# A change to a kernel

A Trainium2 kernel in raw Bass. Each change is traced through the code before it is run; then its result is given, and at the end why.

## The inputs

From the reference program:

~~~python
kernel_name = 'mk_lm_tower_d2_tok_ids1024_r4_63945b'
~~~

The reference program's inputs, by name, type and shape:

~~~text
x: int32 [16, 128]
L0_tok_domain_map: int32 [50257]
L0_tok_emb_table: float32 [50257, 256]
L0_tok_W_exp: float32 [8, 32, 256]
L0_tok_W_proj: float32 [8, 256, 32]
L0_attn_W_dq: float32 [128, 256]
L0_attn_W_uq: float32 [256, 128]
L0_attn_W_dkv: float32 [128, 256]
L0_attn_W_uk: float32 [256, 128]
L0_attn_W_uv: float32 [256, 128]
L0_attn_W_o: float32 [256, 256]
L0_ffn_gate_w: float32 [256, 8]
L0_ffn_gate_b: float32 [8]
L0_ffn_expert_w: float32 [8, 256, 256]
L0_ffn_expert_b: float32 [8, 256]
L1_attn_conv_w: float32 [256, 4]
L1_attn_in_w: float32 [64, 256]
L1_attn_in_b: float32 [64]
L1_attn_dt_w: float32 [16, 256]
L1_attn_dt_b: float32 [16]
L1_attn_tr_w: float32 [64, 16]
L1_attn_out_w: float32 [256, 64]
L1_attn_out_b: float32 [256]
L1_ffn_w_gate: float32 [704, 256]
L1_ffn_w_up: float32 [704, 256]
L1_ffn_w_down: float32 [256, 704]
~~~

## The kernel

This version passes the check below. Parts that the changes do not touch are left out, as marked.

~~~python
import concourse.bass as bass
from concourse import mybir
from contextlib import ExitStack
F32 = mybir.dt.float32
BF16 = mybir.dt.bfloat16
I32 = mybir.dt.int32
ALU = mybir.AluOpType
ACT = mybir.ActivationFunctionType
AX = mybir.AxisListType
SEQS = 16
T = 128
D = 256
KD = D // 128
# ... lines 14 to 19 left out
QUARTERS = 4
# ... lines 21 to 23 left out
STATE = 64
RANK = 16
TAPS = 4
INNER = 704
KI = 6
BLOCK = 16
# ... lines 30 to 32 left out
PAIRS = SEQS // 2
EXPONENT_BITS = 0x7F800000
HALF_BIT = 0x00400000
MAGIC = float(2 ** 22)
WEIGHT_ROUNDINGS = 2
TIE_DOWN = 1.0 + 2.0 ** -22
def tower(nc, ids, domain_map, emb_table, w_expand, w_project, w_dq, w_uqT, w_dq_rows, w_dkv,
          w_uq, w_uk, w_uv, w_oT, gate_w, gate_b, expert_w, expert_b, conv_w, in_wT, in_b, dt_wT,
          dt_b, tr_wT, out_wT, out_b, w_gate, w_up, w_down, out):
    ctx = ExitStack()
    with ctx:
        def sb(name, shape, dt=F32):
            return ctx.enter_context(nc.sbuf_tensor(name, shape, dt))
        def sem(name):
            return ctx.enter_context(nc.semaphore(name))
        def sems(name, count):
            return [sem(f"{name}{k}") for k in range(count)]
        hidden = sb("hidden", [T, SEQS, D])
# ... lines 51 to 55 left out
        ident = sb("ident", [128, 128])
# ... lines 57 to 79 left out
        outw_sb = sb("outw_sb", [STATE + 1, D])
# ... lines 81 to 84 left out
        wguT = sb("wguT", [128, KD, 2 * INNER])
        wdT = sb("wdT", [128, KI, D])
# ... lines 87 to 122 left out
        proj_all = sb("proj_all", [STATE, T, SEQS])
        delta_all = sb("delta_all", [STATE, T + 1, SEQS])
        drive = probs[0:STATE, 0].rearrange("p h q -> p (h q)").rearrange("p (t s) -> p t s", s=SEQS)
        gated_all = probs[0:STATE, 1].rearrange("p h q -> p (h q)").rearrange("p (t s) -> p t s", s=SEQS)
        u_half = sb("u_half", [STATE, SEQS])
        u_tanh = sb("u_tanh", [STATE, SEQS])
        stT = sb("stT", [STATE + 1, 2, T])
        xa, xmag, xq, xqT = n2_tok, y_tok, n3_tok, n2T
        xsc = sb("xsc", [T, 2, 3, D // BLOCK])
        sil, hm = (wgu_tmp[:].rearrange("p k n -> p (k n)")[:, c * 2 * INNER:(c + 1) * 2 * INNER]
                   .rearrange("p (u n) -> p u n", u=2) for c in (0, 1))
        hmag, hq = (wgu_mag[:].rearrange("p k n -> p (k n)")[:, c * 2 * INNER:(c + 1) * 2 * INNER]
                    .rearrange("p (u n) -> p u n", u=2) for c in (0, 1))
        hqT = probsT[:].rearrange("p u h q -> p (u h) q")[:, 0:2 * KI, :].rearrange("p (u k) q -> p u k q", u=2)
# ... lines 137 to 145 stand in the diff
        gathered = sem("gathered")
        stored = sems("stored", 2)
        pool_set = sem("pool_set")
        masks_set = sem("masks_set")
        dve_set = sem("dve_set")
        route_step = sem("route_step")
        prep_pe = sem("prep_pe")
        prep_copied = sem("prep_copied")
        wt_pe = sem("wt_pe")
        wt_copied = sem("wt_copied")
        base_copied = sem("base_copied")
        baseT_done, xT_ready = sem("baseT_done"), sem("xT_ready")
        expand_done, masked = sem("expand_done"), sem("masked")
        maskT_done, eT_ready = sem("maskT_done"), sem("eT_ready")
        proj_done, h1_done = sem("proj_done"), sem("h1_done")
        ln_stats, ln_aggr = sems("ln_stats", 4), sems("ln_aggr", 4)
        ln_eps, ln_rstd, ln_norm = sems("ln_eps", 4), sems("ln_rstd", 4), sems("ln_norm", 4)
        xnT_done, nT_ready = sem("xnT_done"), sem("nT_ready")
        lat_done, lat_ready = sem("lat_done"), sem("lat_ready")
        q_done, q_ready = sem("q_done"), sem("q_ready")
        k_done, k_ready = sem("k_done"), sem("k_ready")
        v_done, v_ready = sem("v_done"), sem("v_ready")
        s_done, s_max, p_ready = sems("s_done", 4), sems("s_max", 4), sems("p_ready", 4)
        pt_done, pt_ready = sems("pt_done", 4), sems("pt_ready", 4)
        y_done, y_rsum, y_scaled, h2_done = sem("y_done"), sem("y_rsum"), sem("y_scaled"), sem("h2_done")
        xn2T_done, n2T_ready = sem("xn2T_done"), sem("n2T_ready")
        gate_done, gate_max, gate_exp = sem("gate_done"), sem("gate_max"), sem("gate_exp")
        gate_step = sems("gate_step", 5)
        w_ready = sem("w_ready")
        wT_done, wT_ready, bias_done = sem("wT_done"), sem("wT_ready"), sem("bias_done")
        moe_done, moe_read = sems("moe_done", 4), sems("moe_read", 4)
        mix_step = sems("mix_step", 2)
        h3_done = sem("h3_done")
        xn3T_done, n3T_ready = sem("xn3T_done"), sem("n3T_ready")
        in_done, p_stored, dt_ready = sem("in_done"), sem("p_stored"), sem("dt_ready")
        delta_done, d_stored = sem("delta_done"), sem("d_stored")
        scan_step = sem("scan_step")
        tanh_done, gated_done, u_ready = sem("tanh_done"), sem("gated_done"), sem("u_ready")
# ... lines 184 to 190 stand in the diff
        block = ctx.enter_context(nc.Block())
        def wait(eng, s, value):
            if isinstance(value, int) and value <= 0:
                return
            eng.wait_ge(s, value)
        def wait_apart(eng, s, value):
            if not isinstance(value, int):
                eng.wait_ge(s, 1)
            eng.wait_ge(s, value)
        def counts(eng, i):
# ... lines 201 to 206 stand in the diff
            if isinstance(i, int):
                return tensor[:, 2 * i + u, :]
            return tensor[:, bass.ds(2 * i + u, 1), :].rearrange("p s d -> p (s d)")
        def over_pairs(eng, body):
            body(-1, front=True, back=False)
            body(0, front=True, back=True)
            with eng.Fori(1, PAIRS - 1) as i:
                body(i, front=True, back=True)
            body(PAIRS - 1, front=False, back=True)
        a_loads = [
# ... lines 217 to 248 left out
        def _(sp):
            sp.dma_start(ids_sb[:], ids).then_inc(ids_loaded, 16)
            for dst, src in b_loads:
                sp.dma_start(dst, src).then_inc(b_weights, 16)
            for dst, src in a_loads:
                sp.dma_start(dst, src).then_inc(a_weights, 16)
            with sp.Fori(0, PAIRS) as i:
                for u in (0, 1):
                    sp.wait_ge(res_ready, 2 * i + u + 1)
                    sp.dma_start(out[bass.ds(2 * i + u, 1), :, :].rearrange("b p n -> p (b n)"),
                                 res[:, u, :]).then_inc(stored[u], 16)
            for u in (0, 1):
                sp.wait_ge(stored[u], 16 * PAIRS)
        @block.gpsimd
        def _(pool):
# ... lines 264 to 271 left out
            pool.memset(ident[:], 1.0).then_inc(pool_set, 1)
# ... lines 273 to 279 left out
            pool.affine_select(out=ident[:], in_=ident[:], compare_op=ALU.is_equal, fill=0.0, base=0,
# ... lines 281 to 285 left out
            pool.wait_ge(gathered, 32 * SEQS)
            def rstd_of(k, u, n):
                pool.wait_ge(ln_aggr[k], n)
                pool.tensor_tensor(rstd[:, k, u, :], meanvar[:, k, u, 1:2], ln_eps_col[:],
                                   ALU.add).then_inc(ln_eps[k], 1)
                pool.wait_ge(ln_eps[k], n)
                pool.tensor_tensor(rstd[:, k, u, :], rstd[:, k, u, :], minus_half[:],
                                   ALU.pow).then_inc(ln_rstd[k], 1)
            def body(i, front, back):
                before, n = counts(pool, i) if back else (None, None)
                fbefore, fn = counts(pool, i + 1) if front else (None, None)
                for u in (0, 1):
                    if front:
                        wait(pool, baseT_done, fbefore)
                        pool.tensor_copy(x_tok[:, u, :], seq(hidden, i + 1, u)).then_inc(base_copied, 1)
                if back:
                    rstd_of(1, 0, n[0])
                if front:
                    rstd_of(0, 0, fn[0])
                    rstd_of(0, 1, fn[1])
                if back:
                    rstd_of(1, 1, n[1])
                    rstd_of(2, 0, n[0])
# ... lines 309 to 332 stand in the diff
            pe.wait_ge(a_weights, 16 * len(a_loads))
            for k in range(KD):
                last = mm(pfront[0][:, 0:LATENT], wuq_sb[:, k, :], wuk_sb[:, k, :],
                          start=(k == 0), stop=(k == KD - 1))
            last.then_inc(prep_pe, 1)
            for k in range(KD):
                last = mm(pback[0][:, 0:D], wuv_sb[:, k, :], woT_sb[:, k, :],
                          start=(k == 0), stop=(k == KD - 1))
            last.then_inc(prep_pe, 1)
            pe.wait_ge(prep_copied, 1)
            mm(pfront[1][:, 0:D], uk_prod[:], wdqr_sb[:], start=True, stop=True).then_inc(prep_pe, 1)
            pe.wait_ge(masks_set, 3)
            def transposes(bank, src, rows=T, chunks=KD):
                for k in range(chunks):
                    last = nc.tensor.transpose(bank[:, k * 128:k * 128 + rows], src[:, k * 128:(k + 1) * 128],
                                               ident[:])
                return last
            def body(i, front, back):
                before, n = counts(pe, i) if back else (None, None)
                fbefore, fn = counts(pe, i + 1) if front else (None, None)
                def scores(u):
                    for g in range(QUARTERS):
                        if u == 0:
                            wait(pe, moe_read[g], before)
# ... lines 357 to 368 left out
                def attend(u):
# ... lines 370 to 379 left out
                    def values_quarter(g):
                        pe.wait_ge(pt_ready[g], n[u])
                        if g == 0:
                            pe.wait_ge(v_ready, n[u])
                            wait(pe, d_stored, before)
# ... lines 385 to 396 left out
                def gate(u):
                    pe.wait_ge(ln_norm[1], n[u])
                    transposes(pback[u], n2_tok[:, u, :]).then_inc(xn2T_done, 1)
# ... lines 400 to 416 left out
                def expert_bias(u):
                    pe.wait_ge(w_ready, n[u])
                    nc.tensor.transpose(pback[u][0:EXPERTS, 0:T], g_w[:, u, :], ident[:]).then_inc(wT_done, 1)
                    pe.wait_ge(wT_ready, n[u])
                    mm(pback[u][:, 0:D], wT[:, u, :], expb_sb[:], start=True, stop=True).then_inc(bias_done, 1)
                def recurrence_inputs(u):
                    pe.wait_ge(ln_norm[2], n[u])
                    transposes(pback[u], n3_tok[:, u, :]).then_inc(xn3T_done, 1)
                    pe.wait_ge(n3T_ready, n[u])
                    now = [(TAPS - 1, k) for k in range(KD)]
                    steps = [now[0]] + [(j, k) for j in range(TAPS - 1) for k in range(KD)] + [now[1]]
# ... lines 428 to 437 left out
                if front:
                    for u in (0, 1):
                        pe.wait_ge(base_copied, fn[u])
                        wait(pe, v_ready, fbefore)
                        transposes(pfront[u], x_tok[:, u, :]).then_inc(baseT_done, 1)
                if back:
                    scores(0)
                if front:
                    for u in (0, 1):
                        pe.wait_ge(xT_ready, fn[u])
# ... lines 448 to 453 left out
                if front:
                    for u in (0, 1):
                        pe.wait_ge(masked, fn[u])
                        transposes(pfront[u], e_tok[:, u, :]).then_inc(maskT_done, 1)
                if back:
                    attend(0)
                if front:
                    for u in (0, 1):
                        pe.wait_ge(eT_ready, fn[u])
# ... lines 463 to 469 left out
                if front:
                    for u in (0, 1):
                        pe.wait_ge(ln_norm[0], fn[u])
                        transposes(pfront[u], n_tok[:, u, :]).then_inc(xnT_done, 1)
# ... lines 474 to 477 left out
                if front:
                    for u in (0, 1):
                        pe.wait_ge(nT_ready, fn[u])
# ... lines 481 to 489 left out
                if front:
                    for u in (0, 1):
                        pe.wait_ge(lat_ready, fn[u])
# ... lines 493 to 499 left out
                if front:
                    for u in (0, 1):
                        pe.wait_ge(q_ready, fn[u])
# ... lines 503 to 509 left out
                if front:
                    for u in (0, 1):
                        pe.wait_ge(k_ready, fn[u])
                        mm(pfront[u][:, 0:D], latT[:, u, 1, :], veff_sb[:], start=True,
# ... lines 514 to 518 left out
            over_pairs(pe, body)
            pe.wait_ge(qh[9], WEIGHT_ROUNDINGS)
            pe.wait_ge(moe_read[3], SEQS)
            n_tiles = 2 * INNER // 128
            job = 0
            for m in range(n_tiles):
                bank = job % QUARTERS
                if job >= QUARTERS:
                    pe.wait_ge(wt_copied, job - QUARTERS + 1)
                for k in range(KD):
                    last = nc.tensor.transpose(pq[:, bank, k * 128:(k + 1) * 128],
                                               wgu_raw[:, m, k * 128:(k + 1) * 128], ident[:])
                last.then_inc(wt_pe, 1)
                job += 1
            for k in range(KI):
                bank = job % QUARTERS
                pe.wait_ge(wt_copied, job - QUARTERS + 1)
                rows = min(128, INNER - 128 * k)
                for m in range(KD):
                    last = nc.tensor.transpose(pq[0:rows, bank, m * 128:(m + 1) * 128],
                                               wd_raw[:, m, k * 128:k * 128 + rows], ident[:])
# ... lines 540 to 592 stand in the diff
                nc.scalar.activation(dst, src, ACT.Copy, **kw).then_inc(s, 1)
            act.wait_ge(prep_pe, 1)
            copy(uk_prod[:], pfront[0][:, 0:LATENT], prep_copied)
            act.wait_ge(prep_pe, 2)
            copy(veff_sb[:], pback[0][:, 0:D], prep_copied)
            act.wait_ge(prep_pe, 3)
            act.wait_ge(dve_set, 2)
            copy(keff_pad[:, :, :, 0:HS],
                 pfront[1][:, 0:D].rearrange("p (g c d) -> p c g d", g=QUARTERS, d=HS), prep_copied)
            def body(i, front, back):
                before, n = counts(act, i) if back else (None, None)
                fbefore, fn = counts(act, i + 1) if front else (None, None)
                def exps(u):
                    for g in range(QUARTERS):
                        act.wait_ge(s_max[g], n[u])
                        if g == 0:
                            wait(act, pt_done[3], before)
                        for j in range(HPQ):
                            h = HPQ * g + j
                            last = nc.scalar.activation(probs[:, u, h, :], pq[:, g, j * T:(j + 1) * T], ACT.Exp,
                                                        bias=neg_max[:, u, h:h + 1])
                        last.then_inc(p_ready[g], 1)
                def probs_out(u, g):
                    act.wait_ge(pt_done[g], n[u])
                    copy(probsT[:, u, HPQ * g:HPQ * (g + 1), :].rearrange("p h q -> p (h q)"),
                         pq[:, g, :], pt_ready[g])
                def gate(u):
                    act.wait_ge(xn2T_done, n[u])
                    copy(n2T[:, u].rearrange("p k t -> p (k t)"), pback[u][:, 0:D], n2T_ready)
# ... lines 622 to 633 left out
                if front:
                    for u in (0, 1):
                        act.wait_ge(baseT_done, fn[u])
# ... lines 637 to 640 left out
                if front:
                    for u in (0, 1):
                        act.wait_ge(maskT_done, fn[u])
# ... lines 644 to 650 left out
                if front:
                    for u in (0, 1):
                        act.wait_ge(xnT_done, fn[u])
                        copy(nT[:, u].rearrange("p k t -> p (k t)"), pfront[u][:, 0:D], nT_ready)
# ... lines 655 to 657 left out
                if front:
                    for u in (0, 1):
                        act.wait_ge(lat_done, fn[u])
                        copy(latT[:, u].rearrange("p k t -> p (k t)"), pfront[u][:, 0:D], lat_ready)
                if back:
                    recurrence_inputs(0)
                    expert_bias(1)
                if front:
                    for u in (0, 1):
                        act.wait_ge(q_done, fn[u])
                        copy(qT[:, u].rearrange("p g t -> p (g t)"), pfront[u][:, :], q_ready, scale=HS ** -0.5)
                    for u in (0, 1):
                        act.wait_ge(k_done, fn[u])
                        copy(kT[:, u].rearrange("p g t -> p (g t)"), pfront[u][:, :], k_ready)
                if back:
                    recurrence_inputs(1)
            over_pairs(act, body)
# ... lines 675 to 735 stand in the diff
            V.memset(n3T[:], 0.0).then_inc(dve_set, 1)
            V.memset(stT[:], 1.0).then_inc(dve_set, 1)
            V.memset(ones_row[:], 1.0).then_inc(dve_set, 1)
            V.memset(delta_all[:, T, :], 0.0).then_inc(dve_set, 1)
            dve.wait_ge(b_weights, 16 * len(b_loads))
# ... lines 741 to 747 stand in the diff
            V.tensor_copy(wuq_pad[:, :, :, 0:HS],
                          wuqT_sb[:].rearrange("p (g c d) -> p c g d", g=QUARTERS, d=HS)).then_inc(dve_set, 1)
            for j in range(TAPS):
                for k in range(KD):
                    if j == TAPS - 1:
                        last = V.scalar_tensor_tensor(out=intap[:, j, k, 0:STATE], in0=inw_sb[:, k, :],
                                                      scalar=convw_sb[:, k, j:j + 1], in1=inw_sb[:, k, :],
                                                      op0=ALU.mult, op1=ALU.add)
                    else:
                        last = V.tensor_scalar(intap[:, j, k, 0:STATE], inw_sb[:, k, :],
                                               convw_sb[:, k, j:j + 1], None, ALU.mult)
            last.then_inc(dve_set, 1)
            dve.wait_ge(gathered, 32 * SEQS)
            dve.wait_ge(pool_set, 5 + DOMAINS)
            V.tensor_copy(dom_f[:], dom_i[:]).then_inc(route_step, 1)
            dve.wait_ge(route_step, 1)
# ... lines 764 to 774 stand in the diff
                                ALU.mult).then_inc(ln_norm[k], 1)
            def body(i, front, back):
                before, n = counts(dve, i) if back else (None, None)
                fbefore, fn = counts(dve, i + 1) if front else (None, None)
                def maxima(u):
                    for g in range(QUARTERS):
                        dve.wait_ge(s_done[g], n[u])
                        V.tensor_reduce(neg_max[:, u, HPQ * g:HPQ * (g + 1)],
                                        pq[:, g, :].rearrange("p (h k) -> p h k", h=HPQ), AX.X, ALU.max,
                                        negate=True).then_inc(s_max[g], 1)
                def probs_out(u, g):
                    dve.wait_ge(pt_done[g], n[u])
                    V.tensor_copy(probsT[:, u, HPQ * g:HPQ * (g + 1), :].rearrange("p h q -> p (h q)"),
                                  pq[:, g, :]).then_inc(pt_ready[g], 1)
                def attention_out(u):
                    yv = pback[u][:, 0:HEADS * (HS + 1)].rearrange("p (h d) -> p h d", h=HEADS)
                    dve.wait_ge(y_done, n[u])
                    V.reciprocal(rsum[:, u, :], yv[:, :, HS]).then_inc(y_rsum, 1)
                    dve.wait_ge(y_rsum, n[u])
                    V.tensor_tensor(y_tok[:, u, :].rearrange("p (h d) -> p h d", h=HEADS), yv[:, :, 0:HS],
                                    rsum[:, u, :].unsqueeze(2).to_broadcast([T, HEADS, HS]),
                                    ALU.mult).then_inc(y_scaled, 1)
                    dve.wait_ge(y_scaled, n[u])
                    V.tensor_tensor(seq(hidden, i, u), seq(hidden, i, u), y_tok[:, u, :], ALU.add).then_inc(h2_done, 1)
                    ln_stat(1, u, n[u], seq(hidden, i, u), h2_done)
                def gate(u):
                    dve.wait_ge(gate_done, n[u])
                    V.tensor_reduce(g_small[:, u, 0:1], pback[u][:, 0:EXPERTS], AX.X, ALU.max,
                                    negate=True).then_inc(gate_max, 1)
                def gate_weights(u):
                    dve.wait_ge(gate_exp, n[u])
                    V.reciprocal(g_small[:, u, 2:3], g_small[:, u, 1:2]).then_inc(gate_step[0], 1)
                    dve.wait_ge(gate_step[0], n[u])
                    V.tensor_scalar(g_prob[:, u, :], g_exp[:, u, :], g_small[:, u, 2:3], None,
                                    ALU.mult).then_inc(gate_step[1], 1)
# ... lines 810 to 814 left out
                    V.scalar_tensor_tensor(out=g_small[:, u, 4:5], in0=g_small[:, u, 3:4], scalar=0.0,
                                           in1=g_small[:, u, 3:4], op0=ALU.is_equal,
                                           op1=ALU.add).then_inc(gate_step[3], 1)
                    dve.wait_ge(gate_step[3], n[u])
                    V.reciprocal(g_small[:, u, 5:6], g_small[:, u, 4:5]).then_inc(gate_step[4], 1)
                    dve.wait_ge(gate_step[4], n[u])
                    V.tensor_scalar(g_w[:, u, :], g_kept[:, u, :], g_small[:, u, 5:6], None,
                                    ALU.mult).then_inc(w_ready, 1)
                def mix(u):
# ... lines 824 to 838 left out
                    dve.wait_ge(moe_read[QUARTERS - 1], n[u])
                    V.tensor_tensor(acc[:, u, :], acc[:, u, :], acc2[:, u, :], ALU.add).then_inc(mix_step[0], 1)
                    dve.wait_ge(bias_done, n[u])
                    dve.wait_ge(mix_step[0], n[u])
                    V.tensor_tensor(acc[:, u, :], pback[u][:, 0:D], acc[:, u, :], ALU.add).then_inc(mix_step[1], 1)
                    dve.wait_ge(mix_step[1], n[u])
                    V.tensor_tensor(seq(hidden, i, u), seq(hidden, i, u), acc[:, u, :], ALU.add).then_inc(h3_done, 1)
# ... lines 846 to 850 left out
                def projected(u):
                    dve.wait_ge(in_done, n[u])
                    V.tensor_scalar(step_major(proj_all, u), pback[u][0:STATE, 0:T], inb_sb[:], None,
                                    ALU.add).then_inc(p_stored, 1)
                def deltas(u):
                    dve.wait_ge(delta_done, n[u])
                    V.tensor_copy(step_major(delta_all, u), pback[u][0:STATE, 0:T]).then_inc(d_stored, 1)
                if back:
                    maxima(0)
                if front:
                    for u in (0, 1):
                        dve.wait_ge(expand_done, fn[u])
                        V.tensor_tensor(e_tok[:, u, :].rearrange("p (n e) -> p n e", n=DOMAINS),
                                        pfront[u][:, 0:D].rearrange("p (n e) -> p n e", n=DOMAINS),
                                        seq(routed, i + 1, u).unsqueeze(2).to_broadcast([T, DOMAINS, EXPAND]),
                                        ALU.mult).then_inc(masked, 1)
# ... lines 867 to 871 left out
                if front:
                    for u in (0, 1):
                        dve.wait_ge(proj_done, fn[u])
                        V.scalar_tensor_tensor(out=seq(hidden, i + 1, u), in0=pfront[u][:, 0:D], scalar=0.1,
                                               in1=seq(hidden, i + 1, u), op0=ALU.mult, op1=ALU.add).then_inc(h1_done, 1)
# ... lines 877 to 897 left out
                if front:
                    for u in (0, 1):
                        dve.wait_ge(v_done, fn[u])
                        V.tensor_copy(v_aug[:, u, :, 0:HS],
                                      pfront[u][:, 0:D].rearrange("p (h d) -> p h d", h=HEADS)).then_inc(v_ready, 1)
# ... lines 903 to 905 left out
            over_pairs(dve, body)
            dve.wait_ge(d_stored, SEQS)
            dve.wait_ge(p_stored, SEQS)
            V.tensor_scalar(u_half[:], delta_all[:, 0, :], 0.5, None, ALU.mult).then_inc(u_ready, 1)
            V.tensor_tensor(drive[:], proj_all[:], delta_all[:, 1:T + 1, :], ALU.add).then_inc(scan_step, 1)
            dve.wait_ge(scan_step, 1)
            V.tensor_scalar(drive[:], drive[:], 0.5, None, ALU.mult).then_inc(scan_step, 1)
            dve.wait_ge(scan_step, 2)
            dve.wait_ge(u_ready, 1)
            for t in range(T):
                dve.wait_ge(tanh_done, t + 1)
                V.scalar_tensor_tensor(out=gated_all[:, t, :], in0=u_tanh[:], scalar=1.0, in1=u_half[:],
                                       op0=ALU.add, op1=ALU.mult).then_inc(gated_done, 1)
                dve.wait_ge(gated_done, t + 1)
                V.scalar_tensor_tensor(out=u_half[:], in0=gated_all[:, t, :], scalar=0.5, in1=drive[:, t, :],
                                       op0=ALU.mult, op1=ALU.add).then_inc(u_ready, 1)
            n_tiles = 2 * INNER // 128
            for job in range(n_tiles + KI):
                bank = job % QUARTERS
                dve.wait_ge(wt_pe, job + 1)
                if job < n_tiles:
                    V.tensor_copy(wguT[:, :, job * 128:(job + 1) * 128],
                                  pq[:, bank, 0:D].rearrange("p (k n) -> p k n", k=KD)).then_inc(wt_copied, 1)
                else:
# ... lines 930 to 977 stand in the diff
    from concourse.bass_utils import run_bass_kernel_spmd
    x = {k: np.asarray(v) for k, v in inputs.items()}
    p = "L0_attn_"
    laid = {
        "ids": x["x"].T,
        "domain_map": x["L0_tok_domain_map"].reshape(-1, 1),
        "emb_table": x["L0_tok_emb_table"],
        "w_expand": x["L0_tok_W_exp"].reshape(DOMAINS * EXPAND, D).T,
        "w_project": x["L0_tok_W_proj"].transpose(0, 2, 1).reshape(DOMAINS * EXPAND, D),
        "w_dq": x[p + "W_dq"].T,
# ... lines 988 to 1016 left out
    args.append(nc.dram_tensor("result", (SEQS, T, D), F32, kind="ExternalOutput").ap())
# ... lines 1018 to 1020 left out
~~~

## The check

Each version is built for the chip and then run in the instruction-level simulator with its race detector on. The run must end, and the outputs must be finite and agree with the reference within bounds. A version can fail by a data race, a semaphore race, a deadlock, NaN or inf, wrong values, a read of memory that it has not written, or a refusal by the build. The simulator fills memory that was never written with NaN and refuses most reads of bytes that still belong to an earlier tile.

## Change 1, to the kernel above

~~~diff
--- before.py
+++ after.py
@@ -137,9 +137,13 @@
         hsc = sb("hsc", [T, 2, 3, INNER // BLOCK])
         res = sb("res", [T, 2, D])
         wsc = sb("wsc", [128, 3, 2 * INNER // 128 * D // BLOCK])
-        pq = ctx.enter_context(nc.psum_tensor("pq", [128, QUARTERS, 512], F32))
-        pback = [ctx.enter_context(nc.psum_tensor(f"pback{u}", [128, 512], F32)) for u in (0, 1)]
-        pfront = [ctx.enter_context(nc.psum_tensor(f"pfront{u}", [128, 512], F32)) for u in (0, 1)]
+        psum = ctx.enter_context(nc.psum_tensor("psum", [128, 8, 512], F32))
+        pq = psum[:, 0:4, :]
+        pback = [psum[:, 4 + u, :] for u in (0, 1)]
+        pfront = [psum[:, 6 + u, :] for u in (0, 1)]
+        pgu = [psum[:, 3 * u:3 * u + 3, :].rearrange("p b n -> p (b n)") for u in (0, 1)]
+        poutp, pxT = psum[:, 6, 0:D], psum[:, 6, D:2 * D]
+        pdown = psum[:, 7, 0:D]
         ids_loaded = sem("ids_loaded")
         a_weights = sem("a_weights")
         b_weights = sem("b_weights")
@@ -184,7 +188,7 @@
         st_ready, outp_done, h4_done = sem("st_ready"), sem("outp_done"), sem("h4_done")
         qx = sems("qx", 10)
         xqT_done, xqT_ready = sem("xqT_done"), sem("xqT_ready")
-        gu_done, sil_tanh, sil_gate, hm_ready = sem("gu_done"), sem("sil_tanh"), sem("sil_gate"), sem("hm_ready")
+        gu_done, sil_gate, hm_ready = sem("gu_done"), sem("sil_gate"), sem("hm_ready")
         qh = sems("qh", 10)
         hqT_done, hqT_ready = sems("hqT_done", 2), sems("hqT_ready", 2)
         down_done, res_ready = sem("down_done"), sem("res_ready")
@@ -201,6 +205,18 @@
             if isinstance(i, int):
                 return 2 * i, [2 * i + 1, 2 * i + 2]
             return eng.snap(2 * i), [eng.snap(2 * i + 1), eng.snap(2 * i + 2)]
+        def count(eng, i, u, ahead=0):
+            return 2 * i + u + ahead + 1 if isinstance(i, int) else eng.snap(2 * i + (u + ahead + 1))
+        def over_steps(eng, step):
+            step(0, 0, 3)
+            step(0, 1, 3)
+            with eng.Fori(1, PAIRS - 2) as i:
+                step(i, 0, 3)
+                step(i, 1, 3)
+            step(PAIRS - 2, 0, 3)
+            step(PAIRS - 2, 1, 2)
+            step(PAIRS - 1, 0, 1)
+            step(PAIRS - 1, 1, 0)
         def later(eng, n, by):
             return n + by if isinstance(n, int) else eng.snap(n + by)
         def seq(tensor, i, u):
@@ -309,24 +325,40 @@
                     rstd_of(2, 1, n[1])
             over_pairs(pool, body)
             def states(i, u, n):
-                if isinstance(n, int) and n <= 2:
-                    pool.wait_ge(gated_done, T)
                 wait(pool, outp_done, later(pool, n, -2))
                 g, p = ((x[:, :, 2 * i + u] if isinstance(i, int)
                          else x[:, :, bass.ds(2 * i + u, 1)].rearrange("p t s -> p (t s)"))
                         for x in (gated_all, proj_all))
                 pool.tensor_tensor(stT[0:STATE, u, :], g, p, ALU.add).then_inc(st_ready, 1)
-            def c_body(i, front, back):
-                if back:
-                    _, n = counts(pool, i)
-                    if front or not isinstance(i, int) or True:
-                        states(i, 1, n[1])
-                        rstd_of(3, 1, n[1])
-                if front:
-                    _, fn = counts(pool, i + 1)
-                    states(i + 1, 0, fn[0])
-                    rstd_of(3, 0, fn[0])
-            over_pairs(pool, c_body)
+            def rescale(values, scales, dst, given, n):
+                v3, d3 = (x.rearrange("p (b e) -> p b e", e=BLOCK) for x in (values, dst))
+                pool.tensor_tensor(d3, v3, scales.unsqueeze(2).to_broadcast(list(v3.shape)),
+                                   ALU.mult).then_inc(given, 1)
+            def x_rescaled(u, n):
+                pool.wait_ge(qx[8], n)
+                wait(pool, xqT_done, later(pool, n, -2))
+                rescale(xa[:, u, :], xsc[:, u, 1, :], xq[:, u, :], qx[9], n)
+            def h_rescaled(u, n):
+                pool.wait_ge(qh[8], later(pool, n, WEIGHT_ROUNDINGS))
+                wait(pool, hqT_done[1], later(pool, n, -2))
+                rescale(hm[:, u, :], hsc[:, u, 1, :], hq[:, u, :], qh[9], n)
+            pool.wait_ge(gated_done, T)
+            states(0, 0, 1)
+            states(0, 1, 2)
+            rstd_of(3, 0, 1)
+            x_rescaled(0, 1)
+            rstd_of(3, 1, 2)
+            states(1, 0, 3)
+            x_rescaled(1, 2)
+            def step(i, u, left):
+                if left >= 3:
+                    states(i + 1 + u, 1 - u, count(pool, i, u, 3))
+                if left >= 2:
+                    rstd_of(3, u, count(pool, i, u, 2))
+                h_rescaled(u, count(pool, i, u))
+                if left >= 2:
+                    x_rescaled(u, count(pool, i, u, 2))
+            over_steps(pool, step)
         @block.tensor
         def _(pe):
             mm = nc.tensor.matmul
@@ -540,53 +572,53 @@
                 last.then_inc(wt_pe, 1)
                 job += 1
             pe.wait_ge(wt_copied, job)
-            def c_front(u, n):
+            def outp(u, n):
                 pe.wait_ge(st_ready, n)
-                mm(pfront[u][:, 0:D], stT[:, u, :], outw_sb[:], start=True, stop=True).then_inc(outp_done, 1)
+                wait(pe, xqT_ready, later(pe, n, -1))
+                mm(poutp, stT[:, u, :], outw_sb[:], start=True, stop=True).then_inc(outp_done, 1)
+            def x_transposed(u, n):
                 pe.wait_ge(qx[9], n)
-                transposes(pfront[u], xq[:, u, :]).then_inc(xqT_done, 1)
-            def c_up(u, n):
+                transposes(pxT, xq[:, u, :]).then_inc(xqT_done, 1)
+            def gate_up(u, n):
                 pe.wait_ge(xqT_ready, n)
-                wait(pe, hm_ready, later(pe, n, -1))
                 for c in range(3):
                     c0, c1 = c * 512, min((c + 1) * 512, 2 * INNER)
                     for k in range(KD):
-                        last = mm(pq[:, c, 0:c1 - c0], xqT[:, u, k, :], wguT[:, k, c0:c1],
+                        last = mm(pgu[u][:, c0:c1], xqT[:, u, k, :], wguT[:, k, c0:c1],
                                   start=(k == 0), stop=(k == KD - 1))
                 last.then_inc(gu_done, 1)
-            def c_down(u, n):
+            def down(u, n):
                 pe.wait_ge(qh[9], later(pe, n, WEIGHT_ROUNDINGS))
-                wait(pe, hqT_ready[0], later(pe, n, -1))
-                for k in range(4):
-                    last = nc.tensor.transpose(pq[:, 3, k * 128:(k + 1) * 128], hq[:, u, k * 128:(k + 1) * 128],
-                                               ident[:])
-                last.then_inc(hqT_done[0], 1)
-                for k in range(4, KI):
-                    rows = min(128, INNER - 128 * k)
-                    last = nc.tensor.transpose(pback[u][0:rows, (k - 4) * 128:(k - 3) * 128],
-                                               hq[:, u, k * 128:k * 128 + rows], ident[:])
-                last.then_inc(hqT_done[1], 1)
-                pe.wait_ge(hqT_ready[0], n)
-                pe.wait_ge(hqT_ready[1], n)
                 for k in range(KI):
                     rows = min(128, INNER - 128 * k)
-                    last = mm(pback[u][:, 256:256 + D], hqT[0:rows, u, k, :], wdT[0:rows, k, :],
+                    last = nc.tensor.transpose(pgu[u][0:rows, k * 128:(k + 1) * 128],
+                                               hq[:, u, k * 128:k * 128 + rows], ident[:])
+                    if k == 3:
+                        last.then_inc(hqT_done[0], 1)
+                last.then_inc(hqT_done[1], 1)
+                wait(pe, res_ready, later(pe, n, -1))
+                for k in range(KI):
+                    rows = min(128, INNER - 128 * k)
+                    if k in (0, 4):
+                        pe.wait_ge(hqT_ready[k // 4], n)
+                    last = mm(pdown, hqT[0:rows, u, k, :], wdT[0:rows, k, :],
                               start=(k == 0), stop=(k == KI - 1))
                 last.then_inc(down_done, 1)
-            def c_body(i, front, back):
-                if back:
-                    _, n = counts(pe, i)
-                    c_front(1, n[1])
-                    c_down(0, n[0])
-                    c_up(1, n[1])
-                if front:
-                    _, fn = counts(pe, i + 1)
-                    c_front(0, fn[0])
-                if back:
-                    c_down(1, n[1])
-                if front:
-                    c_up(0, fn[0])
-            over_pairs(pe, c_body)
+            outp(0, 1)
+            x_transposed(0, 1)
+            outp(1, 2)
+            gate_up(0, 1)
+            x_transposed(1, 2)
+            outp(0, 3)
+            def step(i, u, left):
+                if left >= 1:
+                    gate_up(1 - u, count(pe, i, u, 1))
+                down(u, count(pe, i, u))
+                if left >= 2:
+                    x_transposed(u, count(pe, i, u, 2))
+                if left >= 3:
+                    outp(1 - u, count(pe, i, u, 3))
+            over_steps(pe, step)
         @block.scalar
         def _(act):
             def copy(dst, src, s, **kw):
@@ -675,61 +707,61 @@
             for t in range(T):
                 act.wait_ge(u_ready, t + 1)
                 nc.scalar.activation(u_tanh[:], u_half[:], ACT.Tanh).then_inc(tanh_done, 1)
-            def c_front(u, n):
+            def x_transposed(u, n):
                 act.wait_ge(xqT_done, n)
-                copy(xqT[:, u].rearrange("p k t -> p (k t)"), pfront[u][:, 0:D], xqT_ready)
-            def c_silu(u, n):
+                copy(xqT[:, u].rearrange("p k t -> p (k t)"), pxT, xqT_ready)
+            def silu(u, n):
                 act.wait_ge(gu_done, n)
-                nc.scalar.activation(sil[:, u, :], pq[:, 0:2, :].rearrange("p b n -> p (b n)")[:, 0:INNER],
-                                     ACT.Tanh, scale=0.5).then_inc(sil_tanh, 1)
-            def c_down(u, n):
+                wait(act, hm_ready, later(act, n, -2))
+                nc.scalar.activation(sil[:, u, :], pgu[u][:, 0:INNER], ACT.Silu).then_inc(sil_gate, 1)
+            def h_transposed(u, n):
                 act.wait_ge(hqT_done[0], n)
-                copy(hqT[:, u, 0:4, :].rearrange("p k t -> p (k t)"), pq[:, 3, :], hqT_ready[0])
+                copy(hqT[:, u, 0:4, :].rearrange("p k t -> p (k t)"), pgu[u][:, 0:512], hqT_ready[0])
                 act.wait_ge(hqT_done[1], n)
                 rows = INNER - 128 * (KI - 1)
-                nc.scalar.activation(hqT[:, u, KI - 2, :], pback[u][:, 0:T], ACT.Copy)
-                copy(hqT[0:rows, u, KI - 1, :], pback[u][0:rows, T:2 * T], hqT_ready[1])
-            def c_body(i, front, back):
-                if back:
-                    _, n = counts(act, i)
-                    c_front(1, n[1])
-                    c_down(0, n[0])
-                    c_silu(1, n[1])
-                if front:
-                    _, fn = counts(act, i + 1)
-                    c_front(0, fn[0])
-                if back:
-                    c_down(1, n[1])
-                if front:
-                    c_silu(0, fn[0])
-            over_pairs(act, c_body)
+                nc.scalar.activation(hqT[:, u, KI - 2, :], pgu[u][:, 512:640], ACT.Copy)
+                copy(hqT[0:rows, u, KI - 1, :], pgu[u][0:rows, 640:768], hqT_ready[1])
+            x_transposed(0, 1)
+            silu(0, 1)
+            x_transposed(1, 2)
+            def step(i, u, left):
+                if left >= 1:
+                    silu(1 - u, count(act, i, u, 1))
+                h_transposed(u, count(act, i, u))
+                if left >= 2:
+                    x_transposed(u, count(act, i, u, 2))
+            over_steps(act, step)
         @block.vector
         def _(dve):
             V = nc.vector
-            def fp4(src, tmp, mag, dst, sc, steps, n):
+            def fp4(k, src, tmp, mag, dst, sc, steps, n):
                 s3, t3, d3 = (x.rearrange("p (b e) -> p b e", e=BLOCK) for x in (src, tmp, dst))
-                def per_block(k):
-                    return sc[:, k, :].unsqueeze(2).to_broadcast([s3.shape[0], s3.shape[1], BLOCK])
-                V.tensor_reduce(sc[:, 0, :], s3, AX.X, ALU.max, apply_absolute_value=True).then_inc(steps[0], 1)
-                dve.wait_ge(steps[0], n)
-                V.tensor_scalar(sc[:, 1, :], sc[:, 0, :], 1.0 / 6.0, 1e-12, ALU.mult, ALU.max).then_inc(steps[1], 1)
-                dve.wait_ge(steps[1], n)
-                V.tensor_scalar(sc[:, 0, :], sc[:, 1, :], TIE_DOWN, None, ALU.mult).then_inc(steps[2], 1)
-                dve.wait_ge(steps[2], n)
-                V.reciprocal(sc[:, 2, :], sc[:, 0, :]).then_inc(steps[3], 1)
-                dve.wait_ge(steps[3], n)
-                V.tensor_tensor(t3, s3, per_block(2), ALU.mult).then_inc(steps[4], 1)
-                dve.wait_ge(steps[4], n)
-                V.tensor_scalar(mag.bitcast(I32), tmp.bitcast(I32), EXPONENT_BITS, HALF_BIT,
-                                ALU.bitwise_and, ALU.bitwise_or).then_inc(steps[5], 1)
-                dve.wait_ge(steps[5], n)
-                V.tensor_scalar(mag, mag, 1.5, MAGIC, ALU.max, ALU.mult).then_inc(steps[6], 1)
-                dve.wait_ge(steps[6], n)
-                V.tensor_tensor(tmp, tmp, mag, ALU.add).then_inc(steps[7], 1)
-                dve.wait_ge(steps[7], n)
-                V.tensor_tensor(tmp, tmp, mag, ALU.subtract).then_inc(steps[8], 1)
-                dve.wait_ge(steps[8], n)
-                V.tensor_tensor(d3, t3, per_block(1), ALU.mult).then_inc(steps[9], 1)
+                def per_block(c):
+                    return sc[:, c, :].unsqueeze(2).to_broadcast([s3.shape[0], s3.shape[1], BLOCK])
+                if k > 0:
+                    dve.wait_ge(steps[k - 1], n)
+                if k == 0:
+                    V.tensor_reduce(sc[:, 0, :], s3, AX.X, ALU.max, apply_absolute_value=True).then_inc(steps[0], 1)
+                elif k == 1:
+                    V.tensor_scalar(sc[:, 1, :], sc[:, 0, :], 1.0 / 6.0, 1e-12, ALU.mult,
+                                    ALU.max).then_inc(steps[1], 1)
+                elif k == 2:
+                    V.tensor_scalar(sc[:, 0, :], sc[:, 1, :], TIE_DOWN, None, ALU.mult).then_inc(steps[2], 1)
+                elif k == 3:
+                    V.reciprocal(sc[:, 2, :], sc[:, 0, :]).then_inc(steps[3], 1)
+                elif k == 4:
+                    V.tensor_tensor(t3, s3, per_block(2), ALU.mult).then_inc(steps[4], 1)
+                elif k == 5:
+                    V.tensor_scalar(mag.bitcast(I32), tmp.bitcast(I32), EXPONENT_BITS, HALF_BIT,
+                                    ALU.bitwise_and, ALU.bitwise_or).then_inc(steps[5], 1)
+                elif k == 6:
+                    V.tensor_scalar(mag, mag, 1.5, MAGIC, ALU.max, ALU.mult).then_inc(steps[6], 1)
+                elif k == 7:
+                    V.tensor_tensor(tmp, tmp, mag, ALU.add).then_inc(steps[7], 1)
+                elif k == 8:
+                    V.tensor_tensor(tmp, tmp, mag, ALU.subtract).then_inc(steps[8], 1)
+                else:
+                    V.tensor_tensor(d3, t3, per_block(1), ALU.mult).then_inc(steps[9], 1)
             V.memset(wuq_pad[:], 0.0).then_inc(dve_set, 1)
             V.memset(keff_pad[:], 0.0).then_inc(dve_set, 1)
             V.memset(v_aug[:], 1.0).then_inc(dve_set, 1)
@@ -741,7 +773,8 @@
             for done, raw in ((1, wgu_raw), (2, wd_raw)):
                 width = raw.shape[1] * raw.shape[2]
                 flat, tmp, mag = (x[:].rearrange("p k n -> p (k n)")[:, 0:width] for x in (raw, wgu_tmp, wgu_mag))
-                fp4(flat, tmp, mag, flat, wsc[:, :, 0:width // BLOCK], qh, done)
+                for k in range(10):
+                    fp4(k, flat, tmp, mag, flat, wsc[:, :, 0:width // BLOCK], qh, done)
                 dve.wait_ge(qh[9], done)
             dve.wait_ge(a_weights, 16 * len(a_loads))
             dve.wait_ge(dve_set, 7)
@@ -764,11 +797,15 @@
             V.tensor_tensor(routed[:], dom_f[:].unsqueeze(2).to_broadcast([T, SEQS, DOMAINS]),
                             dom_no[:].unsqueeze(1).to_broadcast([T, SEQS, DOMAINS]), ALU.is_equal).then_inc(route_step, 1)
             dve.wait_ge(route_step, 2)
-            def ln_stat(k, u, n, x, ready):
+            def ln_stats_of(k, u, n, x, ready):
                 wait_apart(dve, ready, n)
                 V.bn_stats(stats[:, k, u, :], x).then_inc(ln_stats[k], 1)
+            def ln_aggregate(k, u, n):
                 wait_apart(dve, ln_stats[k], n)
                 V.bn_aggr(meanvar[:, k, u, :], stats[:, k, u, :]).then_inc(ln_aggr[k], 1)
+            def ln_stat(k, u, n, x, ready):
+                ln_stats_of(k, u, n, x, ready)
+                ln_aggregate(k, u, n)
             def ln_apply(k, u, n, x, dst):
                 dve.wait_ge(ln_rstd[k], n)
                 V.tensor_scalar(dst, x, meanvar[:, k, u, 0:1], rstd[:, k, u, :], ALU.subtract,
@@ -930,48 +967,71 @@
                     k = job - n_tiles
                     rows = min(128, INNER - 128 * k)
                     V.tensor_copy(wdT[0:rows, k, :], pq[0:rows, bank, 0:D]).then_inc(wt_copied, 1)
-            def c_front(i, u, n):
+            def add_outp(i, u, n):
                 dve.wait_ge(outp_done, n)
-                V.tensor_tensor(seq(hidden, i, u), pfront[u][:, 0:D], seq(hidden, i, u), ALU.add).then_inc(h4_done, 1)
-                ln_stat(3, u, n, seq(hidden, i, u), h4_done)
+                V.tensor_tensor(seq(hidden, i, u), poutp, seq(hidden, i, u), ALU.add).then_inc(h4_done, 1)
+            def x_norm(i, u, n):
+                wait(dve, qx[9], later(dve, n, -2))
                 ln_apply(3, u, n, seq(hidden, i, u), xa[:, u, :])
-                dve.wait_ge(ln_norm[3], n)
-                fp4(xa[:, u, :], xa[:, u, :], xmag[:, u, :], xq[:, u, :], xsc[:, u], qx, n)
-            def c_silu(u, n):
-                g = pq[:, 0:2, :].rearrange("p b n -> p (b n)")[:, 0:INNER]
-                y = pq[:, 1:3, :].rearrange("p b n -> p (b n)")[:, INNER - 512:2 * INNER - 512]
-                dve.wait_ge(sil_tanh, n)
-                V.scalar_tensor_tensor(out=sil[:, u, :], in0=sil[:, u, :], scalar=1.0, in1=g,
-                                       op0=ALU.add, op1=ALU.mult).then_inc(sil_gate, 1)
+            def x_fp4(k, u, n):
+                if k == 0:
+                    dve.wait_ge(ln_norm[3], n)
+                fp4(k, xa[:, u, :], xa[:, u, :], xmag[:, u, :], xq[:, u, :], xsc[:, u], qx, n)
+            def h_product(u, n):
                 dve.wait_ge(sil_gate, n)
-                V.scalar_tensor_tensor(out=hm[:, u, :], in0=sil[:, u, :], scalar=0.5, in1=y,
-                                       op0=ALU.mult, op1=ALU.mult).then_inc(hm_ready, 1)
-            def c_quant(u, n):
-                dve.wait_ge(hm_ready, n)
-                fp4(hm[:, u, :], hm[:, u, :], hmag[:, u, :], hq[:, u, :], hsc[:, u], qh,
+                wait(dve, qh[9], later(dve, n, WEIGHT_ROUNDINGS - 2))
+                V.tensor_tensor(hm[:, u, :], sil[:, u, :], pgu[u][:, INNER:2 * INNER],
+                                ALU.mult).then_inc(hm_ready, 1)
+            def h_fp4(k, u, n):
+                if k == 0:
+                    dve.wait_ge(hm_ready, n)
+                fp4(k, hm[:, u, :], hm[:, u, :], hmag[:, u, :], hq[:, u, :], hsc[:, u], qh,
                     later(dve, n, WEIGHT_ROUNDINGS))
-            def c_out(i, u, n, earlier):
+            def result(i, u, n, stores_before):
                 dve.wait_ge(down_done, n)
-                wait(dve, stored[u], earlier)
-                V.tensor_tensor(res[:, u, :], pback[u][:, 256:256 + D], seq(hidden, i, u), ALU.add).then_inc(res_ready, 1)
-            def c_body(i, front, back):
-                if back:
-                    before, n = counts(dve, i)
-                    c_front(i, 1, n[1])
-                    c_silu(1, n[1])
-                    earlier = 16 * i if isinstance(i, int) else dve.snap(16 * i)
-                    c_out(i, 0, n[0], earlier)
-                if front:
-                    _, fn = counts(dve, i + 1)
-                    c_front(i + 1, 0, fn[0])
-                if back:
-                    c_quant(1, n[1])
-                if front:
-                    c_silu(0, fn[0])
-                    c_quant(0, fn[0])
-                if back:
-                    c_out(i, 1, n[1], earlier)
-            over_pairs(dve, c_body)
+                wait(dve, stored[u], stores_before)
+                V.tensor_tensor(res[:, u, :], pdown, seq(hidden, i, u), ALU.add).then_inc(res_ready, 1)
+            for u in (0, 1):
+                add_outp(0, u, u + 1)
+                ln_stat(3, u, u + 1, seq(hidden, 0, u), h4_done)
+                x_norm(0, u, u + 1)
+                for k in range(9):
+                    x_fp4(k, u, u + 1)
+            h_product(0, 1)
+            def step(i, u, left):
+                n, after = count(dve, i, u), count(dve, i, u, 2)
+                if left >= 2:
+                    add_outp(i + 1, u, after)
+                h_fp4(0, u, n)
+                if left >= 2:
+                    ln_stats_of(3, u, after, seq(hidden, i + 1, u), h4_done)
+                h_fp4(1, u, n)
+                if left >= 2:
+                    ln_aggregate(3, u, after)
+                h_fp4(2, u, n)
+                h_fp4(3, u, n)
+                if left >= 2:
+                    x_norm(i + 1, u, after)
+                h_fp4(4, u, n)
+                for k in range(4):
+                    if left >= 2:
+                        x_fp4(k, u, after)
+                    h_fp4(5 + k, u, n)
+                if left >= 2:
+                    x_fp4(4, u, after)
+                if isinstance(i, int):
+                    if 2 * i + u > 0:
+                        result(i - 1 + u, 1 - u, n - 1, 16 * (i - 1 + u))
+                else:
+                    result(i - 1 + u, 1 - u, count(dve, i, u, -1),
+                           dve.snap(16 * i - 16) if u == 0 else dve.snap(16 * i))
+                for k in range(5, 9):
+                    if left >= 2:
+                        x_fp4(k, u, after)
+                if left >= 1:
+                    h_product(1 - u, count(dve, i, u, 1))
+            over_steps(dve, step)
+            result(PAIRS - 1, 1, SEQS, 16 * (PAIRS - 1))
 def kernel(**inputs):
     import numpy as np
     import concourse.bacc as bacc
~~~

### Trace

1. Hunks in order.
- PSUM: one `psum` [128, 8, 512]. `pq` is banks 0-3, `pback` 4-5, `pfront` 6-7; new views are `pgu[0]` 0-2, `pgu[1]` 3-5, `poutp`/`pxT` the halves of bank 6, `pdown` in bank 7.
- `sil_tanh` removed.
- `count`, `over_steps` added.
- Pool: `states` reordered; the last FP4 multiply (`qx[9]`, `qh[9]`) moves to Pool.
- PE: `outp`, `x_transposed`, `gate_up`, `down` in a new pipeline.
- ACT: `ACT.Silu` replaces Tanh; copies read the new banks.
- DVE: `fp4` becomes one step `k` per call; `ln_stat` is split.
- DVE tail: two items interleaved; `result` is one item late.

2. Size and views. 8 × 512 × 4 = 16 KiB per partition, all of PSUM, and 4+2+2 banks were used before. `psum[:, 4 + u, :]` is 2-D, so `pback[u][:, 0:D]` and `pq[:, g, ...]` keep their meaning. `gate_up` writes 0:512, 512:1024 and 1024:1408, each inside one bank. The Trainium skill's PSUM page limits a matmul to one bank, and this keeps it. `down` transposes 768 columns, four in the first bank and two in the second.

3. Loop coverage. With n = 2i+u+1, `over_steps` runs n = 1, 2, then i = 1..5 (n = 3..12), then 13, 14, 15, 16. `left >= 3` holds through n = 13, so `outp` and `states` reach 16. `left >= 2` holds through 14, so `x_transposed`, `add_outp` and `rstd_of` reach 16. `left >= 1` holds through 15, so `gate_up` reaches 16. The prologue issues states 1-3, outp 1-3, x 1-2 and gate_up 1, so no count is missing. `states(i + 1 + u, 1 - u, ...)`: at i=5, u=1, n=12 it addresses pair 7, u 0, item 15, in bounds. `result(i - 1 + u, 1 - u)`: at n=3 (i=1, u=0) pair 0, u 1, count 2, stores 0; at n=4 pair 1, u 0, count 3, stores 16. The final call is count 16, stores 112. All agree with `stored[u]` at 16 per pair.

4. Does bank 6 collide between PE, DVE and ACT? `outp(n)` waits `xqT_ready` n-1, so ACT has copied item n-1. `x_transposed(n)` waits `qx[9]` n, which follows `x_norm(n)`, which follows the `h4_done` of `add_outp(n)`; DVE has left the bank. PE order is `x_transposed(n)` then `outp(n+1)`. So PE, DVE, PE, ACT take strict turns. For n=2 in the prologue: `outp(1, 2)` waits `xqT_ready` 1. Closed, and nothing accumulates across calls there, so a cleared `has_written` bit is harmless.

5. `pgu[u]`. `gate_up(n)` fills three banks; ACT `silu` waits `gu_done` n; DVE `h_product` waits `sil_gate` n and reads 704:1408; then `hm_ready`, the `qh` steps and Pool's `qh[9]` n+2 lead to `down(n)`, which overwrites. ACT copies 0:512 after `hqT_done[0]` while PE writes 512:768: different banks. The refill `gate_up(n+2)` is in PE step n+1, after `down(n)`, which waited `hqT_ready[1]` n. The other parity has banks of its own. No collision.

6. Bank 7. `down(n)` waits `res_ready` n-1 before its first `pdown` matmul, and `result(n)` waits `down_done` n. The six matmuls accumulate alone in that bank. Closed. First uses of banks 4-7 after the tower: `outp(1)` needs `st_ready`, hence `gated_done` T, hence DVE past `d_stored` and `p_stored`; banks 0-3 by `pe.wait_ge(wt_copied, job)`.

7. Reuse of SBUF buffers.
- `xa`, `xsc`: `x_norm(n)` waits `qx[9]` n-2, after Pool's read.
- `xq`: Pool waits `xqT_done` n-2.
- `xqT`: the ACT copy n waits `xqT_done` n, whose transpose follows `gate_up(n-2)` on PE; the skill's TensorE page says matmuls complete in program order.
- `sil`: `hm_ready` n-2.
- `hm`, `hsc`: `h_product(n)` waits `qh[9]` at n, which is item n-2 plus two weight roundings.
- `hq`: Pool waits `hqT_done[1]` n-2.
- `hqT`: ACT waits `hqT_done`, later on PE than `down(n-2)`.
- `stT`: `states(n)` waits `outp_done` n-2; the slot has the same parity.
- `stats`, `meanvar`, `rstd` with index 3: item n+2 is written after DVE waited `ln_norm[3]` n in `x_fp4(0)`, so both the Pool and DVE reads are over.

8. Interleaved `fp4`. Each k > 0 waits `steps[k-1]` at its own n, k = 0 waits `ln_norm[3]` or `hm_ready`. The in-place k=4 write follows k=0's read by steps 0 to 3. `xmag` and `hmag` are rewritten only after the `[9]` wait for the earlier item. x and h use separate tiles and semaphores. No unordered DVE pair appears.

9. Two engines increment `qh[9]`: DVE twice for weights, Pool for items. Can they mix? DVE does `dve.wait_ge(qh[9], done)` after each weight, and Pool's first increment waits `qh[8]` 3, incremented later by DVE. They are ordered, so no semaphore race.

10. Deadlock, middle trip n=5. DVE: `add_outp(7)` needs `outp(7)`, last in PE step 4, behind `x_transposed(6)` (`qx[9]` 6 from DVE and Pool step 4) and `down(4)` (`qh[9]` 6, `res_ready` 3 from DVE step 4). `x_norm(7)` needs Pool `rstd_of` 7, ahead of `h_rescaled(5)` in Pool's step; before it `states(8)` needs `outp_done` 6, from PE step 3. `result(4)` needs `down_done` 4, whose ACT copies are in ACT step 4. ACT `silu(6)` needs `gate_up(6)`, first in PE step 5, needing `xqT_ready` 6 of ACT step 4, and `hm_ready` 4. `h_product(6)` follows from `silu(6)`. Every wait points to earlier work.
Prologue: DVE's second `add_outp` needs `outp` 2, needing `xqT_ready` 1, from Pool's `x_rescaled(0, 1)`; Pool reaches it after two `states` and one `rstd_of`. End: n=16 needs `res_ready` 15, issued in DVE's step 16 after `h_fp4(8)`. SP then stores. No cycle.

11. Operand legality. Pool's `rescale` touches SBUF only, with a broadcast of [T, 44] or [T, 16] scales over 16. `h_product`, `add_outp` and `result` each take one PSUM input. The copy of `hqT` rows 0:64 for k=5 matches the matmul's `0:rows`, so no unwritten rows are read.

12. Values. Tanh form: 0.5·(tanh(g/2)+1)·g·y equals silu(g)·y, so Silu times y is the same product. The skill's ScalarE page lists Silu; its rounding may move an FP4 tie, a few elements at most. Whether the simulator models Silu is not stated. Register use of the many `snap` calls is also not shown; most are consumed by the next wait.

13. Weighing. No fault was met. The riskiest new access is bank 6 shared by `poutp` and `pxT`, closed by `wait(pe, xqT_ready, later(pe, n, -1))` and by the `qx[9]` wait. Residual risk lies in Silu and register pressure. The forecast is a pass.

Verdict before the run: it passes the check (chance of passing: 80 in 100).

### Result

The version passed the check.

## Why change 1 passed

A near version failed with a data race:

~~~text
PsumBankConflict: PSUM bank conflict (core 0): PE WRITE(psum) and the earlier DVE READ(psum) both use PSUM bank 6, partitions 0-31, and nothing orders them: the earlier instruction is DVE instruction #984 and engine PE is only synchronized with DVE instructions through #983.
Prior Instruction I-3566 : DVE TensorTensor wait:S[outp_done]>=2 out=[dt.float32@hidden_set+256:[[4096, 128], [1, 256]]] in=[dt.float32@psum_set+3072:[[4096, 128], [1, 256]], dt.float32@hidden_set+256:[[4096, 128], [1, 256]]] op=AluOpType.add  update:S[h4_done]++1
[cut]
~~~

From that version to this one:

~~~diff
--- before.py
+++ after.py
@@ -144,5 +144,5 @@
         pgu = [psum[:, 3 * u:3 * u + 3, :].rearrange("p b n -> p (b n)") for u in (0, 1)]
         poutp, pxT = psum[:, 6, 0:D], psum[:, 6, D:2 * D]
-        pdown = [psum[:, 7, u * D:(u + 1) * D] for u in (0, 1)]
+        pdown = psum[:, 7, 0:D]
         ids_loaded = sem("ids_loaded")
         a_weights = sem("a_weights")
@@ -575,9 +575,8 @@
             def outp(u, n):
                 pe.wait_ge(st_ready, n)
-                wait(pe, h4_done, later(pe, n, -1))
+                wait(pe, xqT_ready, later(pe, n, -1))
                 mm(poutp, stT[:, u, :], outw_sb[:], start=True, stop=True).then_inc(outp_done, 1)
             def x_transposed(u, n):
                 pe.wait_ge(qx[9], n)
-                wait(pe, xqT_ready, later(pe, n, -1))
                 transposes(pxT, xq[:, u, :]).then_inc(xqT_done, 1)
             def gate_up(u, n):
@@ -598,15 +597,15 @@
                         last.then_inc(hqT_done[0], 1)
                 last.then_inc(hqT_done[1], 1)
-                wait(pe, res_ready, later(pe, n, -2))
+                wait(pe, res_ready, later(pe, n, -1))
                 for k in range(KI):
                     rows = min(128, INNER - 128 * k)
                     if k in (0, 4):
                         pe.wait_ge(hqT_ready[k // 4], n)
-                    last = mm(pdown[u], hqT[0:rows, u, k, :], wdT[0:rows, k, :],
+                    last = mm(pdown, hqT[0:rows, u, k, :], wdT[0:rows, k, :],
                               start=(k == 0), stop=(k == KI - 1))
                 last.then_inc(down_done, 1)
             outp(0, 1)
+            x_transposed(0, 1)
             outp(1, 2)
-            x_transposed(0, 1)
             gate_up(0, 1)
             x_transposed(1, 2)
@@ -992,5 +991,5 @@
                 dve.wait_ge(down_done, n)
                 wait(dve, stored[u], stores_before)
-                V.tensor_tensor(res[:, u, :], pdown[u], seq(hidden, i, u), ALU.add).then_inc(res_ready, 1)
+                V.tensor_tensor(res[:, u, :], pdown, seq(hidden, i, u), ALU.add).then_inc(res_ready, 1)
             for u in (0, 1):
                 add_outp(0, u, u + 1)
~~~

The place most likely to break is PSUM bank 6, where `poutp` and `pxT` are halves of one bank. PE writes both, DVE reads the first and ACT the second. The skill's PSUM page forbids two engines in one bank × quadrant at once, even at disjoint columns; the checker's message enforces the same rule.

The near version's prologue ran `outp(0, 1)`, `outp(1, 2)`, then `x_transposed(0, 1)`. The message names the DVE add waiting `outp_done` >= 2, at psum offset 3072 = 6 × 512: item 2's `add_outp`. The unnamed PE write is likely `x_transposed(0, 1)`. It waits `qx[9]` 1, which covers DVE only through item 1's last FP4 step, likely #983; item 2's add is #984.

Now `x_transposed(0, 1)` precedes `outp(1, 2)`, and `outp` waits `wait(pe, xqT_ready, later(pe, n, -1))`. So item n's transpose and copy are over before item n+1's product enters the bank, and `qx[9]` n covers item n's add. The reorder alone takes away the reported pair. The old `h4_done` wait also left ACT's copy of item n, from n = 2 on, unordered with `outp` n+1; the `xqT_ready` wait closes that (not run separately).

In bank 7, the passing version's `res_ready` wait at n-1 finishes the previous read before PE writes again.

The trace in hindsight. The forecast was right. Step 4 decided it: it went through both halves of bank 6 as one bank, took the prologue's n=2 by hand, and found the `xqT_ready` and `qx[9]` waits and the PE order, `x_transposed(n)` before `outp(n+1)`. The near version's failure bears out that order in the prologue; it had the `qx[9]` wait already, and it does not test the `xqT_ready` wait. Step 6 closed bank 7 by its waits, which the failure does not test. Step 12 rests partly on a guess, "a few elements at most", with no count behind it. The pass settles its two open doubts for the check: the simulator accepts `ACT.Silu` within the bounds, and the added `snap` calls build. Behaviour on a chip is not run.

To carry over. When two PSUM views used by different engines are packed into one bank, order every write against the other view's pending reads as well, and trace the prologue's issue order by hand, since a wait on one item's chain does not cover the next item's read.
